# A change to a kernel

A Trainium2 kernel in raw Bass. Each change is traced through the code before it is run; then its result is given, and at the end why.

## The inputs

From the reference program:

~~~python
kernel_name = 'mk_hybrid_d2_jaxref_r8_174a96'
~~~

The reference program's inputs, by name, type and shape:

~~~text
L0_attn_a_x: float32 [2, 1024, 128]
L0_attn_a_Wq: float32 [1024, 128]
L0_attn_a_Wk: float32 [256, 128]
L0_attn_a_Wv: float32 [256, 128]
L0_attn_a_Wo: float32 [128, 1024]
L0_attn_a_qA: float32 [8, 128]
L0_attn_a_qB: float32 [1024, 8]
L0_attn_a_kA: float32 [8, 128]
L0_attn_a_kB: float32 [256, 8]
L0_attn_a_vA: float32 [8, 128]
L0_attn_a_vB: float32 [256, 8]
L0_attn_a_oA: float32 [8, 1024]
L0_attn_a_oB: float32 [128, 8]
L0_attn_b_Wq: float32 [128, 128]
L0_attn_b_bq: float32 [128]
L0_attn_b_Wk: float32 [128, 128]
L0_attn_b_bk: float32 [128]
L0_attn_b_Wv: float32 [128, 128]
L0_attn_b_bv: float32 [128]
L0_attn_b_Wo: float32 [128, 128]
L0_attn_b_bo: float32 [128]
L0_ffn_gate_query: float32 [16, 128]
L0_ffn_log_temp: float32 []
L0_ffn_w1: float32 [16, 128, 512]
L0_ffn_b1: float32 [16, 512]
L0_ffn_w2: float32 [16, 512, 128]
L0_ffn_b2: float32 [16, 128]
L1_attn_a_Wq: float32 [128, 128]
L1_attn_a_Wk: float32 [128, 128]
L1_attn_a_Wv: float32 [128, 128]
L1_attn_a_Wo: float32 [128, 128]
L1_attn_b_time_decay: float32 [128]
L1_attn_b_time_first: float32 [128]
L1_attn_b_time_mix_k: float32 [1, 1, 128]
L1_attn_b_time_mix_v: float32 [1, 1, 128]
L1_attn_b_time_mix_r: float32 [1, 1, 128]
L1_attn_b_W_key: float32 [128, 128]
L1_attn_b_W_value: float32 [128, 128]
L1_attn_b_W_receptance: float32 [128, 128]
L1_attn_b_W_output: float32 [128, 128]
L1_ffn_ln1_w: float32 [128]
L1_ffn_c_attn_w: float32 [128, 384]
L1_ffn_c_proj_w: float32 [128, 128]
L1_ffn_ln2_w: float32 [128]
L1_ffn_router_w: float32 [128, 8]
L1_ffn_w1: float32 [128, 2048]
L1_ffn_w2: float32 [2048, 128]
~~~

## The kernel

This version passes the check below. Parts that the changes do not touch are left out, as marked.

~~~python
from contextlib import ExitStack, contextmanager
import concourse.bass as bass
from concourse import mybir
import numpy as np
F32 = mybir.dt.float32
U32 = mybir.dt.uint32
BF16 = mybir.dt.bfloat16
F32R = mybir.dt.float32r
ALU = mybir.AluOpType
ACT = mybir.ActivationFunctionType
AX = mybir.AxisListType.X
P = 128
# ... lines 13 to 113 left out
    before = [sum(on_dve[:n + 1]) for n in range(len(units))]
# ... lines 115 to 123 left out
                    else:
                        pe.wait_ge(act_read, n - 3 - before[n - 4])
                for sl, chain in u.chains:
                    for i, (lhsT, rhs) in enumerate(chain):
                        m = pe.matmul(S.PS[0:u.rows, n % 4, sl], lhsT, rhs, start=i == 0, stop=i == len(chain) - 1)
                m.then_inc(bank_ready, 1)
        @block.vector
        def _(dve):
            for n, u in enumerate(units):
                if not on_dve[n]:
                    continue
                dve.wait_ge(bank_ready, n + 1)
                bank = S.PS[0:u.rows, n % 4, 0:used(u)]
                if u.add_scale is not None:
                    dve.scalar_tensor_tensor(u.dst, bank, u.add_scale, u.dst, ALU.mult, ALU.add).then_inc(dve_read, 1)
                elif u.row_bias is not None:
                    dve.tensor_tensor(u.dst.rearrange("p (t c) -> p t c", c=P), bank.rearrange("p (t c) -> p t c", c=P),
                                      u.row_bias.unsqueeze(1).to_broadcast([P, HALF // P, P]), ALU.add).then_inc(dve_read, 1)
                elif u.scale is not None:
                    dve.tensor_scalar(u.dst, bank, u.scale, None, ALU.mult).then_inc(dve_read, 1)
                elif u.bias is not None:
                    dve.tensor_scalar(u.dst, bank, u.bias, None, ALU.add).then_inc(dve_read, 1)
                else:
                    dve.tensor_copy(u.dst, bank).then_inc(dve_read, 1)
        @block.scalar
        def _(act):
            for n, u in enumerate(units):
                if on_dve[n]:
                    continue
                act.wait_ge(bank_ready, n + 1)
                bank = S.PS[0:u.rows, n % 4, 0:used(u)]
                act.activation(u.dst, bank, u.func or (ACT.Identity if u.bias is not None else ACT.Copy),
                               bias=u.bias if u.bias is not None else 0.0,
                               scale=u.scale if u.scale is not None else 1.0).then_inc(act_read, 1)
def channel_units(S, w, dst, src=None, bias=None, func=None, scale=None):
    src = S.XTf if src is None else src
    return [Unit([(slice(0, HALF), [(w, src[:, n * HALF:(n + 1) * HALF])])], dst[:, n * HALF:(n + 1) * HALF],
                 bias=bias, func=func, scale=scale) for n in range(N // HALF)]
def token_units(S, w, dst, src=None, add_scale=None, bias=None):
    src = S.XTf if src is None else src
    units = []
    for g in range(TT // 4):
        chains = [(slice(k * P, (k + 1) * P), [(src[:, (4 * g + k) * P:(4 * g + k + 1) * P], w)]) for k in range(4)]
        units.append(Unit(chains, dst[:, 4 * g:4 * g + 4, :].rearrange("p t c -> p (t c)"), add_scale=add_scale,
                          row_bias=bias))
    return units
def passage(S, src, turn=None, pre=(), add=None, post=None, wcol=None, Y=None, to=None, loads=(), split=None):
    G, PS, eps = TT // 4, S.PS, 1e-5
    units = [u for g in range(G) for u in post[g]] if post else []
    per = len(units) // G
    widths = {}
    if split:
        parts, keys = split
        widths = {(g, n): min(HALF, w - g * HALF) for g in range(2) for n, w in enumerate((T, keys)) if w > g * HALF}
    on_dve = [u.row_bias is not None or n % per == per - 1 or divmod(n, per) in widths for n, u in enumerate(units)]
    before = [sum(on_dve[:n + 1]) for n in range(len(units))]
    part_order = [(g, n, i) for g0, i0 in ((0, 0), (1, 0), (0, 1), (0, 2), (1, 1), (1, 2)) for g, n, i in ((g0, 0, i0), (g0, 1, i0))
                  if (g, n) in widths]
    part_no = {x: k + 1 for k, x in enumerate(part_order)}
    rest_no = {x: k + 1 for k, x in enumerate([(g, n) for g in range(2) for n in range(2) if (g, n) in widths])}
    to = to or (lambda g: S.XTf[:, g * HALF:(g + 1) * HALF])
    def four(x, g):
        return x[:, 4 * g:4 * g + 4, :].rearrange("p t c -> p (t c)")
    def part(g, n, i):
        return parts[:, n, i, g * HALF:g * HALF + widths[g, n]]
    def rest(g, n):
        return units[per * g + n].dst[:, 0:widths[g, n]]
    with phase(S, 19) as (block, (in_turned, in_copied, pre_ready, pre_read, stats_done, var_ready, std_ready, rstd_ready, y_done,
                                  xn_ready, tp_ready, tp_read, post_ready, dve_read, act_read, landed, part_done, rest_done,
                                  stored)):
        if loads or split:
            @block.sync
            def _(sp):
                for dst, at in loads:
                    sp.dma_start(dst, at).then_inc(landed, 16)
                for i in range(3 if split else 0):
                    for n, w in enumerate((T, keys)):
                        sp.wait_ge(part_done, max(part_no[g, n, i] for g in range(2) if (g, n) in widths))
                        for home in homes(S, 0, n, i, keys, True):
                            sp.dma_start(home.rearrange("d h t -> h d t"), parts[:, n, i, 0:w]).then_inc(stored, 16)
                if loads:
                    sp.wait_ge(landed, 16 * len(loads))
                if split:
                    sp.wait_ge(stored, 16 * 9)
        @block.tensor
        def _(pe):
            def turn_in(g):
                if g >= 2:
                    pe.wait_ge(in_copied, g - 1)
                for k in range(4):
                    m = pe.transpose(PS[:, g % 2, k * P:(k + 1) * P], turn[0][:, 4 * g + k, :], S.ident[:])
                m.then_inc(in_turned, 1)
            def first(g):
                if turn:
                    pe.wait_ge(in_copied, g + 1)
                if g >= 2:
                    pe.wait_ge(pre_read, g - 1)
                for sl, chain in pre[g].chains:
                    for i, (lhsT, rhs) in enumerate(chain):
                        m = pe.matmul(PS[:, 2 + g % 2, sl], lhsT, rhs, start=i == 0, stop=i == len(chain) - 1)
                m.then_inc(pre_ready, 1)
            def turn_out(g):
                if turn and g < 2:
                    pe.wait_ge(in_copied, g + 3)
                if g >= 2:
                    pe.wait_ge(tp_read, g - 1)
                pe.wait_ge(xn_ready, 4 * g + 4)
                for k in range(4):
                    m = pe.transpose(PS[:, g % 2, k * P:(k + 1) * P], S.XN[:, 4 * g + k, :], S.ident[:])
                m.then_inc(tp_ready, 1)
            def last(g):
                pe.wait_ge(tp_read, g + 1)
                for n in range(per * g, per * (g + 1)):
                    if n >= 4:
                        if on_dve[n - 4]:
                            pe.wait_ge(dve_read, before[n - 4])
                        else:
                            pe.wait_ge(act_read, n - 3 - before[n - 4])
                    for sl, chain in units[n].chains:
                        for i, (lhsT, rhs) in enumerate(chain):
                            m = pe.matmul(PS[:, 4 + n % 4, sl], lhsT, rhs, start=i == 0, stop=i == len(chain) - 1)
                    m.then_inc(post_ready, 1)
            if turn:
                turn_in(0)
                turn_in(1)
            for g in range(G + 3):
                if pre and g < G:
                    first(g)
                if turn and g + 2 < G:
                    turn_in(g + 2)
                if 0 <= g - 2 < G:
                    turn_out(g - 2)
                if units and 0 <= g - 3 < G:
                    last(g - 3)
        @block.scalar
        def _(act):
            def copy_in(g):
                act.wait_ge(in_turned, g + 1)
                act.activation(turn[1][:, g * HALF:(g + 1) * HALF], PS[:, g % 2, :], ACT.Copy).then_inc(in_copied, 1)
            if turn:
                copy_in(0)
                copy_in(1)
            for g in range(G + 3):
                if turn and g + 2 < G:
                    copy_in(g + 2)
                if g < G:
                    act.wait_ge(var_ready, g + 1)
                    std = S.rstd[:, 0:2 if Y is not None else 1, 4 * g:4 * g + 4]
                    act.activation(std, std, ACT.Sqrt).then_inc(std_ready, 1)
                if 0 <= g - 2 < G:
                    act.wait_ge(tp_ready, g - 1)
                    act.activation(to(g - 2), PS[:, g % 2, :], ACT.Copy, scale=1.0 if wcol is None else wcol).then_inc(tp_read, 1)
                if units and 0 <= g - 3 < G:
                    for n in range(per * (g - 3), per * (g - 2)):
                        if not on_dve[n]:
                            u = units[n]
                            act.wait_ge(post_ready, n + 1)
                            act.activation(u.dst, PS[:, 4 + n % 4, :], ACT.Copy,
                                           scale=u.scale if u.scale is not None else 1.0).then_inc(act_read, 1)
                    for k, n, i in part_order if split else ():
                        if (k, i) in (((0, 0),), ((1, 0), (0, 1)), ((0, 2), (1, 1)), ((1, 2),))[g - 3]:
                            if i == 0:
                                u, m = units[per * k + n], per * k + n
                                act.wait_ge(post_ready, m + 1)
                                act.activation(part(k, n, 0), PS[:, 4 + m % 4, 0:widths[k, n]], ACT.Copy,
                                               scale=u.scale if u.scale is not None else 1.0).then_inc(part_done, 1)
                            else:
                                if i == 1:
                                    act.wait_ge(dve_read, before[per * k + n])
                                else:
                                    act.wait_ge(rest_done, rest_no[k, n])
                                act.activation(part(k, n, i), rest(k, n), ACT.Copy).then_inc(part_done, 1)
        @block.vector
        def _(dve):
            ch = Chain(dve, stats_done)
            for g in range(G + 1):
                if g < G:
                    tiles = range(4 * g, 4 * g + 4)
                    if pre:
                        dve.wait_ge(pre_ready, g + 1)
                        dve.scalar_tensor_tensor(four(src, g), PS[:, 2 + g % 2, :], pre[g].add_scale, four(src, g), ALU.mult,
                                                 ALU.add).then_inc(pre_read, 1)
                        dve.wait_ge(pre_read, g + 1)
                    elif add is not None:
                        ch.link(dve.tensor_tensor(four(src, g), four(src, g), four(add, g), ALU.add))
                    for t in tiles:
                        ch.mark(dve.bn_stats(S.stats[:, t, :], src[:, t, :]))
                    ch.wait()
                    for t in tiles:
                        ch.mark(dve.bn_aggr(S.mv[:, t, :], S.stats[:, t, :]))
                    ch.wait()
                    v = S.mv[:, 4 * g:4 * g + 4, 1]
                    if Y is not None:
                        ch.mark(dve.tensor_scalar(S.rstd[:, 1, 4 * g:4 * g + 4], v, 1 + eps, eps * eps, ALU.mult, ALU.add))
                        ch.wait()
                    dve.tensor_scalar(S.rstd[:, 0, 4 * g:4 * g + 4], v, eps, None, ALU.add).then_inc(var_ready, 1)
                if g >= 1:
                    dve.wait_ge(std_ready, g)
                    std = S.rstd[:, 0:2 if Y is not None else 1, 4 * g - 4:4 * g]
                    dve.reciprocal(std, std).then_inc(rstd_ready, 1)
                    dve.wait_ge(rstd_ready, g)
                    for t in range(4 * g - 4, 4 * g):
                        dve.tensor_scalar(S.XN[:, t, :], src[:, t, :], S.mv[:, t, 0:1], S.rstd[:, 0 if Y is None else 1, t:t + 1],
                                          ALU.subtract, ALU.mult).then_inc(xn_ready, 1)
            for n, u in enumerate(units):
                if split and n % per == per - 1 and n // per >= 2:
                    for k in [x for x in rest_no if x[0] == n // per - 2]:
                        dve.wait_ge(part_done, part_no[k[0], k[1], 1])
                        dve.tensor_tensor(rest(*k), rest(*k), part(*k, 1), ALU.subtract).then_inc(rest_done, 1)
                if on_dve[n]:
                    dve.wait_ge(post_ready, n + 1)
                    bank = PS[:, 4 + n % 4, :]
                    if divmod(n, per) in widths:
                        dve.wait_ge(part_done, part_no[n // per, n % per, 0])
                        dve.scalar_tensor_tensor(rest(*divmod(n, per)), bank[:, 0:widths[divmod(n, per)]],
                                                 u.scale if u.scale is not None else 1.0, part(*divmod(n, per), 0), ALU.mult,
                                                 ALU.subtract).then_inc(dve_read, 1)
                    elif u.row_bias is not None:
                        dve.tensor_tensor(u.dst.rearrange("p (t c) -> p t c", c=P), bank.rearrange("p (t c) -> p t c", c=P),
                                          u.row_bias.unsqueeze(1).to_broadcast([P, HALF // P, P]), ALU.add).then_inc(dve_read, 1)
                    else:
                        dve.tensor_copy(u.dst, bank).then_inc(dve_read, 1)
        @block.gpsimd
        def _(pool):
            for g in range(G if Y is not None else 0):
                pool.wait_ge(rstd_ready, g + 1)
                for t in range(4 * g, 4 * g + 4):
                    pool.tensor_scalar(Y[:, t, :], src[:, t, :], S.mv[:, t, 0:1], S.rstd[:, 0, t:t + 1],
                                       ALU.subtract, ALU.mult).then_inc(y_done, 1)
# ... lines 353 to 359 stand in the diff
def units_of(nk):
    out = []
    for side in range(2):
        js = range(4 * side, 4 * side + 4)
        for kt in range(nk(js[-1])):
            out.append((side, kt, P * next(n for n, j in enumerate(js) if nk(j) > kt)))
    return out
PBUFS, LAG = 4, 2
EARLY, TURN = 3, 3
def row_jobs(nk):
    if nk(NT - 1) == 1:
        return [("window", (i,), side) for side in range(2) for i in range(4)], []
    return ([("quads", (a, a + 2), 0) for a in (0, 1)] + [("pairs", (i,), 1) for i in range(4)]
            + [(kind, (i,), j) for kind, j in (("three", 2), ("full", 3)) for i in range(4)],
            [(kind, (i,), j) for kind, j in (("full", 4), ("full", 5), ("three", 6), ("full", 6), ("full", 7), ("tail", 7)) for i in range(4)])
def column_costs(units):
    shape_change = 460
    costs = []
    for side, kt, c0 in units:
        w = HALF - c0
        cols = [2 * w, 0] if w <= HALF // 2 else [w, w]
        costs.append((cols[0], 4 * w + shape_change, cols[1]))
    return costs
def side_jobs(ng, units, nk, use_max, lead):
    nu = len(units)
    steps = [([], [], []) for _ in range(ng * nu + LAG + 5)]
    costs = column_costs(units)
    def spread(events, s0, n):
        places, done = [], 0
        for s in range(s0, s0 + n):
            first, values, second = costs[(s - 1) % nu][0], costs[(s - 1 - LAG) % nu][1], costs[(s - 1) % nu][2]
            for place, cost in enumerate((first, values, second)):
                if cost:
                    done += cost
                    places.append((done, s, place))
        for k in range(0, len(events), 2):
            due = (k + 1) * done / len(events)
            _, s, place = min(places, key=lambda x: abs(x[0] - due))
            steps[s][place].extend(events[k:k + 2])
    if use_max:
        first, second = row_jobs(nk)
        for g in range(ng):
            jobs = [("rows", g, job) for job in first + second]
            if g == 0:
                jobs = sorted(jobs[:len(first)], key=lambda e: e[2][1][-1] >= 2) + jobs[len(first):]
            whole = ("turn", g, (0, 1))
            s0 = 1 + (g - lead) * nu
            if g >= lead and not second:
                spread(jobs, s0, nu)
                steps[s0 + nu][2].append(whole)
            elif g >= lead:
                late = 2 if g == lead else -EARLY
                spread(jobs, s0 + late, nu - EARLY - late)
                steps[s0 + nu - TURN][1].append(whole)
            elif second:
                rest = jobs[len(first):]
                steps[0][0].extend(jobs[:len(first)] + rest[:4] + [("turn", g, (0,))] + rest[4:10])
                spread(rest[10:], 1, 2)
                steps[3][1].append(("turn", g, (1,)))
            elif g == 0:
                steps[0][0].extend(jobs)
            else:
                steps[0][0].extend(jobs[:4] + [("turn", 0, (0, 1))] + jobs[4:])
                steps[1][2].append(whole)
    for g in range(ng):
        for side in range(2):
            steps[1 + g * nu + last_unit(units, side) + LAG + 1][2].append(("divide", g, side))
    return steps[:1] + [tuple(sorted(events, key=lambda e: e[0] != "rows") for events in places) for places in steps[1:]]
def last_unit(units, side):
    return max(u for u, x in enumerate(units) if x[0] == side)
def four_heads(S, Q, K, V, AO, nk, tri, use_max, SLOTS):
    units, PS, nu, ng = units_of(nk), S.PS, len(units_of(nk)), B * NH // 4
    lead = 0 if not use_max else 2 if nu < 4 else 1
    steps = side_jobs(ng, units, nk, use_max, lead)
    order = [e for places in steps for events in places for e in events]
    number = {e: n for n, e in enumerate(order)}
    turns = [e for e in order if e[0] == "turn"]
    turn_at = {e: k for k, e in enumerate(turns)}
# ... lines 438 to 445 stand in the diff
    second_batch = {(0, 1, 2)[i] if nu < 4 else (1, 4, 7)[i]: i for i in range(3)}
    part_width = (T, keys)
    chunks = [split_b(x)[:, 1, 0:w] for x, w in zip((Q, K), part_width)]
    def cut_on_pool(unit):
        return tri == "diag" and meets(unit)
    def masked_units(U):
        return sum(cut_on_pool(units[V % nu]) for V in range(U + 1))
    def meets(unit):
        side, kt, _ = unit
        return tri == "window" or 4 * side <= kt < 4 * side + 4
    def transfers_of_c(e):
        return 2 if len(e[2]) == 2 else 4
    def c_landed(e):
        return 16 * sum(transfers_of_c(f) for f in turns[:turn_at[e] + 1] if f[1] % SLOTS == e[1] % SLOTS)
    def narrow(U):
        return HALF - units[U % nu][2] <= HALF // 2
    visits = [0]
    for U in range(total):
        visits.append(visits[-1] + (1 if narrow(U) else 2))
    with phase(S, 28) as (block, sems):
        (cols_ready, exp_done, masked, pv_done, evicted, job_ready, job_read, split_done, c_split, c_copied,
         summed, part_done, rest_done, zeroed, v_ready, ones_set, stored) = sems[:17]
        loaded, c_loaded, half_landed, pool_split, joined = sems[17:21], sems[21:25], *sems[25:28]
        def spare(e, w):
            return PS[:, ring[number[e] % len(ring)], 0:w]
        def c_psum(e):
            return spare(e, 64)[0:48 * len(e[2]), :].bitcast(BF16)
        def slot(g, i):
            return 2 * (g % SLOTS) + i // 2
        def stack(i, rows=rows_of_stack):
            return slice(64 * (i % 2), 64 * (i % 2) + rows)
        @block.sync
        def _(sp):
            def load_group(g):
                b, h0 = divmod(4 * g, NH)
                if g >= SLOTS:
                    sp.wait_ge(cols_ready, visits[nu * (g - SLOTS + 1)])
                if b:
                    sp.wait_ge(stored, per_batch)
                for i0, i1 in ((0, 2), (2, 4)) if use_max and g == 0 else ((0, 4),):
                    landing = half_landed if i1 == 2 else loaded[g % SLOTS]
                    at = slice(slot(g, i0), slot(g, i1 - 1) + 1)
                    for i in range(2):
                        heads = slice(h0 + i0 + i, h0 + i1, 2)
                        sp.dma_start(S.Kst[stack(i, products_of), at, :],
                                     S.k_eight[b, 0:products_of // HD8, :, heads, 0:keys].rearrange("c d h t -> (c d) h t")).then_inc(landing, 16)
                        for r0, parts in parts_of_q:
                            sp.dma_start(S.Qst[64 * i + r0:64 * i + r0 + HD8 * parts, at, :],
                                         S.q_parts[b, 0:parts, :, heads, :].rearrange("j d h t -> (j d) h t")).then_inc(landing, 16)
            def load_c(e):
                k, g, sides = turn_at[e], e[1], e[2]
                sp.wait_ge(c_copied, k + 1)
                at, to = slice(slot(g, 0), slot(g, 3) + 1), slice(HALF * sides[0], HALF * (sides[-1] + 1))
                if len(sides) == 2:
                    for i in range(2):
                        sp.dma_start(S.Qst[64 * i + products_of:64 * i + rows_of_stack, at, to],
                                     S.ct[48 * i:48 * (i + 1), k % 2, :]).then_inc(c_loaded[g % SLOTS], 16)
                for n in range(4 if len(sides) == 1 else 0):
                    i = n // 2 + 2 * (n % 2)
                    sp.dma_start(S.Qst[64 * (i % 2) + products_of:64 * (i % 2) + rows_of_stack, slot(g, i), to],
                                 S.ct[12 * n:12 * (n + 1), k % 2, :]).then_inc(c_loaded[g % SLOTS], 16)
            def store_batch():
                for i in range(3):
                    for n in range(2):
                        sp.wait_ge(part_done, 2 * i + n + 1)
                        for to in homes(S, 1, n, i, keys, use_max):
                            sp.dma_start(to.rearrange("d h t -> h d t"), S.parts[:, n, i, 0:part_width[n]]).then_inc(stored, 16)
            load_group(0)
            if use_max:
                for i in range(2):
                    sp.dma_start(S.Kst[64 * i + products_of:64 * i + rows_of_stack, :, :].rearrange("p s (n c) -> p (s n) c", c=P),
                                 S.ones_b[0:3, :].unsqueeze(1).to_broadcast([3, 2 * SLOTS * keys // P, P])).then_inc(ones_set, 16)
            for g in range(1, SLOTS if lead == 2 else 1):
                load_group(g)
            for e in turns:
                if e[1] < lead:
                    load_c(e)
                    if e[2] == (0,):
                        load_group(lead)
            for g in range(SLOTS if lead == 2 else 1 + sum(e[2] == (0,) for e in turns), SLOTS):
# ... lines 526 to 536 left out
        def _(pe):
            def cols(U, h):
# ... lines 539 to 542 left out
                if h == 0 and use_max and kt == 0:
# ... lines 544 to 577 left out
            def score_pair(two):
# ... lines 579 to 589 left out
                def piece(jq, at, k0, k1, first, n=0):
                    for bank, heads in each:
                        i = heads[n]
                        rows = stack(i, products_of)
# ... lines 594 to 651 left out
            for s, places in enumerate(steps):
# ... lines 653 to 656 left out
                if use_max and 0 <= U - LAG < total:
                    values(U - LAG)
                if not use_max and 0 <= U - LAG < total and (U - LAG) % 2:
# ... lines 660 to 665 left out
        def evict(eng, V):
            (g, u), side = divmod(V, nu), units[V % nu][0]
            if u == last_unit(units, side):
# ... lines 669 to 672 left out
                if use_max:
# ... lines 674 to 697 left out
        def _(act):
# ... lines 699 to 703 left out
            for s in range(1, total + LAG + 2):
                U = s - 1
                if use_max and U in second_batch:
                    parts(second_batch[U])
                for half in range(1 if U < total and narrow(U) else 2):
# ... lines 709 to 721 left out
                    if use_max and half == 0 and 0 <= U - LAG < total:
                        evict(act, U - LAG)
        @block.gpsimd
        def _(pool):
# ... lines 726 to 730 left out
            for U in range(total):
                if use_max and U in second_batch:
# ... lines 733 to 744 left out
        def _(dve):
            own = Chain(dve, split_done)
            for s, places in enumerate(steps):
                V = s - 1 - LAG
                if not use_max and 0 <= V < total:
                    evict(dve, V)
                if not use_max and s - 1 in second_batch:
# ... lines 752 to 807 left out
def narrow_attention(S, Q, K, V, nk, tri, use_max):
    with ExitStack() as ctx:
# ... lines 810 to 816 left out
        four_heads(S, Q, K, V.rearrange("p (b t c) -> p b t c", b=B, c=P), AO, nk, tri, use_max, SLOTS)
# ... lines 818 to 1390 left out
def attention_l0b(S, D):
    with ExitStack() as ctx:
# ... lines 1393 to 1398 left out
        with ExitStack() as S.ctx:
# ... lines 1400 to 1405 left out
            with phase(S, 13) as (block, (squared, summed, rooted, inverse, done, divided, turned, copied, halved, part_done,
                                          q_rest, k_rest, stored)):
                @block.sync
                def _(sp):
                    for n, i in part_order:
                        sp.wait_ge(part_done, part_no[n, i])
                        for home in homes(S, 0, n, i, T, False):
                            sp.dma_start(home.rearrange("d h t -> h d t"), parts[:, n, i, :]).then_inc(stored, 16)
                    sp.wait_ge(stored, 16 * 11)
# ... lines 1415 to 1698 left out
def program(nc, D, out):
    with ExitStack() as ctx:
# ... lines 1701 to 1712 left out
        S.before, S.behind = (S.sb(x, [P, 2, P], BF16) for x in ("before", "behind"))
# ... lines 1714 to 1733 left out
        with phase(S, 2) as (block, (added, stored)):
# ... lines 1735 to 1740 left out
            def _(sp):
                for g in range(4):
                    four = slice(4 * g, 4 * g + 4)
                    sp.wait_ge(added, g + 1)
                    sp.dma_start(out.rearrange(by_token, p=P)[:, four, :], S.X[:, four, :]).then_inc(stored, 16)
                sp.wait_ge(stored, 16 * 4)
# ... lines 1747 to 1803 left out
~~~

## The check

Each version is built for the chip and then run in the instruction-level simulator with its race detector on. The run must end, and the outputs must be finite and agree with the reference within bounds. A version can fail by a data race, a semaphore race, a deadlock, NaN or inf, wrong values, a read of memory that it has not written, or a refusal by the build. The simulator fills memory that was never written with NaN and refuses most reads of bytes that still belong to an earlier tile.

## Change 1, to the kernel above

~~~diff
--- before.py
+++ after.py
@@ -353,7 +353,7 @@
 def homes(S, b, n, i, keys, use_max):
     if n == 0:
         return [S.q_parts[b, i]]
-    copies = ((0, 1, 2), (3, 4), (5,)) if use_max else ((0, 1, 2), (3, 4, 5), (6, 7))
+    copies = ((0, 1, 2), (3, 4, 5), (6,)) if use_max else ((0, 1, 2), (3, 4, 5), (6, 7))
     return [S.k_eight[b, c, :, :, 0:keys] for c in copies[i]]
 def by_group(*lists):
     return list(zip(*lists))
@@ -438,8 +438,8 @@
     first, second = row_jobs(nk)
     last_rows = {e: number["rows", e[1], (second if second and e[2][-1] else first)[-1]] for e in turns}
     pairs, ring = (2, (4, 5, 6)) if use_max else (3, (6,))
-    products_of, rows_of_stack, per_batch = (48, 51, 144) if use_max else (64, 64, 176)
-    parts_of_q = ((0, 3), (24, 2), (40, 1)) if use_max else ((0, 3), (24, 3), (48, 2))
+    products_of, rows_of_stack, per_batch = (56, 59, 160) if use_max else (64, 64, 176)
+    parts_of_q = ((0, 3), (24, 3), (48, 1)) if use_max else ((0, 3), (24, 3), (48, 2))
     per_group = 16 * 2 * (1 + len(parts_of_q))
     keys = P * nk(NT - 1)
     total = ng * nu
~~~

### Trace

1. Hunks, in order.
 - `homes`, `use_max` branch: the K copies change from ((0,1,2),(3,4),(5,)) to ((0,1,2),(3,4,5),(6,)). It touches DRAM `S.k_eight[b, c]`, and the number of DMAs in every loop over `homes(..., True)`, so also the totals on `stored`.
 - `four_heads`: `products_of, rows_of_stack, per_batch` become 56, 59, 160, and `parts_of_q` becomes ((0,3),(24,3),(48,1)). These touch rows of `S.Kst` and `S.Qst`, the DMA row ranges, and the waits on `stored`. `per_group` keeps its formula.

2. Do the K rows and Q rows pair correctly? `load_group` reads `k_eight[b, 0:products_of // HD8, ...]`. The old 48 rows were six products, so `HD8` is 8 and 56 rows are copies 0..6. K rows 0..23 hold part 0, rows 24..47 part 1, rows 48..55 part 2. Q rows 0..23 hold q parts 0,1,2, rows 24..47 hold 0,1,2 again, and rows 48..55 hold part 0. Every product has both factors, and the added one is K1·Q2. The values are sound and slightly finer.

3. Do the rows fit? `stack(i)` gives 64*(i%2) up to +59, so 0..58 and 64..122. Neither half reaches the other or passes partition 127. The ones go to rows 64i+56..58 from `S.ones_b[0:3, :]`, three rows; c goes to `products_of:rows_of_stack`, also three rows, matching twelve `ct` rows over three rows and four blocks of P columns in HALF. The 48 in `S.ct[48 * i:48 * (i + 1)...]` counts c rows, not products, so it need not follow.

4. Is copy 6 inside `k_eight`? The `use_max` false branch already names copies 6 and 7, and its loader takes 64 // 8 = 8 copies. The bound closes there.

5. Group load counts. Each half issues one K DMA and three Q DMAs, so two halves give 8 × 16 = 128. `per_group` = 16*2*(1+3) = 128. It agrees; `parts_of_q` has three entries before and after.

6. Batch 1 store count. `store_batch` issues for i=0: 1+3, for i=1: 1+3, for i=2: 1+1, ten DMAs in all, 160. `per_batch` is 160, so `sp.wait_ge(stored, per_batch)` before loading batch 1 needs all of them. That use closes.

7. Who else calls `homes` with True? `passage`, when `split` is set: `for home in homes(S, 0, n, i, keys, True)` followed by `.then_inc(stored, 16)`. By hand: i=0 brings `stored` to at most 64 (one Q, three K). i=1 used to add three DMAs to reach 112; now it adds four to reach 128. i=2 adds one Q and one K, ending at 160 instead of 144. The closing wait is still `sp.wait_ge(stored, 16 * 9)`, that is 144. The count was exact before and is now one DMA short.

8. Does an earlier wait order those ten DMAs? The waits between them are on `part_done`, which orders the source `parts`, not the preceding DMAs. No other wait on `stored` is in this block. Several transfers may therefore be in flight while SP waits for 144. The Trainium skill's DMA page says that completion is not FIFO per issuing engine, and that DMAs in flight sharing a semaphore can let an intermediate wait pass before an earlier one has fully landed. Nine out of ten completions, or partial engine increments of the tenth, can meet 144. Which increments meet it is not fixed.

9. What follows the short wait? The sync block ends with one transfer possibly outstanding. Its last increments of `stored` are ordered with nothing after the phase. Its data, for instance `k_eight[0, 6]`, is read by `load_group(0)`, which has no `stored` wait when b is 0. That is also an unordered DRAM write and read, but it comes later than the wait. The body of `phase` is left out, so whether it clears semaphores is not used here.

10. Other `homes` caller: `attention_l0b` passes False, so 3 + 8 = 11, matching `16 * 11`. That branch is unchanged.

11. Weighing: the layout, row bounds and `per_batch` are consistent. The fault is `16 * 9` in `passage` against ten stores. It is met first as a wait that different increments can satisfy; the DRAM race on `k_eight` stands behind it. A hang is excluded since 160 exceeds 144, and step 2 leaves the values correct if the transfer lands in time. The forecast is a semaphore race on `stored`, with the data race as the nearest alternative.

Verdict before the run: it fails with a semaphore race (chance of passing: 5 in 100).

### Result

The version failed with a semaphore race.

~~~text
SemaphoreRace: SP (I-15721) waits for semaphore $118 stage_sem18 >= 144, which can be met by SP (I-15422) (incremented it to 16), SP (I-15424) (incremented it to 32), SP (I-15425) (incremented it to 48), SP (I-15426) (incremented it to 64), SP (I-15428) (incremented it to 80), SP (I-15430) (incremented it to 96), SP (I-15431) (incremented it to 112), SP (I-15432) (incremented it to 128), SP (I-15434) (incremented it to 144) and also by SP (I-15424) (incremented it to 32), SP (I-15425) (incremented it to 48), SP (I-15426) (incremented it to 64), SP (I-15428) (incremented it to 80), SP (I-15430) (incremented it to 96), SP (I-15431) (incremented it to 112), SP (I-15432) (incremented it to 128), SP (I-15434) (incremented it to 144), SP (I-15436) (incremented it to 160): on hardware the wait may pass after either.
~~~

## Trying a fix

Step 7 found this fault. SP (I-15721) waits for stage_sem18, the last semaphore of `passage`, which is `stored`, at 144, while SP (I-15436) raises it to 160. The repair has to make the closing `16 * 9` count all ten stores.

~~~diff
--- before.py
+++ after.py
@@ -205,5 +205,5 @@
                     sp.wait_ge(landed, 16 * len(loads))
                 if split:
-                    sp.wait_ge(stored, 16 * 9)
+                    sp.wait_ge(stored, 16 * 10)
         @block.tensor
         def _(pe):
~~~

With `homes` returning one Q home and three K homes twice, then one and one, ten stores add 160, so `16 * 10` needs every increment and only one set meets it. The wait also puts copy 6 ahead of `load_group(0)`. Batch 1 already counts 160 in `per_batch`. The remaining risk is a left-out line that still sizes rows, scales or a DRAM tensor for six products; the full branch's eight copies make a size fault less likely. Chance of passing: 85 in 100.

The patched version passed the check.

The run confirms that `16 * 10` ends the semaphore race on `stored` and that the seven-copy layout agrees with the reference; the patched version was not run on a chip. The patch cures the fault: the wait now needs every increment of the ten stores. It keeps the whole change and gives up no overlap beyond the wait for the last store, which the original also made. No other printed total needs mending.

## Why change 1 failed

The message rests on this rule: for DMAs in flight on one semaphore, a wait for at least a count is sound only if the increments that it does not count are ordered after the wait or after those that it counted. Here one of ten is left over, and the waits on `part_done` order only the source of each store. The DMA page of the Trainium skill supports it, since completion is not FIFO per issuing engine. Before the change the total was exact, 4 + 3 + 2 = 9 stores, so no increment was left over.

On a chip the phase's closing wait would no longer guarantee that every store landed; `load_group(0)` reads `S.k_eight` with no `stored` wait for batch 0, so stale K rows are possible (not run), unless left-out code in `phase` or later delays it.

The trace in hindsight. Step 7 decided it, with step 8 giving the reason. Both hold. Recounted: `stored` reaches 64, 128, 160; `per_group` is 16*2*4 = 128; `per_batch` is 160; the False branch gives 3 + 8 = 11. The result settles that the short wait is reported as a semaphore race. The pass of the patched version supports steps 2 to 6 in the simulator: rows, copy 6 and `per_batch` hold. The second hazard of step 9, the unordered read of `k_eight[0, 6]`, is not named in the message and was not shown by a run; the patched version does not have it, since its wait covers all ten stores. Step 9 leaves the body of `phase` open, as it says.

To carry over. When a change alters how many DMAs a shared helper such as `homes` produces, recount every caller's total wait on the completion semaphore, including literal constants such as `16 * 9` in functions that the diff does not touch.
